# Pool-engine zeroing of the two adjacency window buffers before the epoch-by-epoch adjacency build, with the matching waits in the move-out loop

A Trainium2 kernel in raw Bass, reviewed for correctness before it was run.

## The reference

~~~python
import numpy as np
import jax
import jax.numpy as jnp
def _softmax(x, axis=-1):
    return jax.nn.softmax(x, axis=axis)
def _gelu(x):
    return jax.nn.gelu(x, approximate=True)
def _silu(x):
    return jax.nn.silu(x)
def _sigmoid(x):
    return jax.nn.sigmoid(x)
def _layernorm(x, axis=-1, eps=1e-05):
    m = jnp.mean(x, axis=axis, keepdims=True)
    v = jnp.var(x, axis=axis, keepdims=True)
    return (x - m) / jnp.sqrt(v + eps)
def _scatter_add(tgt, idx, src, axis=0):
    return tgt.at[idx].add(src)
def _segment_sum(src, seg, n):
    return jax.ops.segment_sum(src, seg, n)
kernel_name = 'mk_gnn_preln_d4_gnn_r32_c1ab6c'
def setup_inputs(seed: int=0):
    np.random.seed(seed)
    _w = jnp.asarray
    def _rec_inputs():
        import jax
        import jax.numpy as jnp
        _gk = jax.random.key(seed)
        x = -0.0003713 + 1 * jax.random.normal(jax.random.fold_in(_gk, 1), (3125, 128), jnp.float32)
        _s = jax.random.randint(jax.random.fold_in(_gk, 2), (50000,), 0, 3125, jnp.int32)
        _d = jax.random.randint(jax.random.fold_in(_gk, 3), (50000,), 0, 3125, jnp.int32)
        _loop = jnp.arange(3125, dtype=jnp.int32)
        src = jnp.concatenate([_s, _d, _loop])
        dst = jnp.concatenate([_d, _s, _loop])
        _o = jnp.argsort(dst, stable=True)
        src = src[_o]
        dst = dst[_o]
        edge_type_8 = jax.random.randint(jax.random.fold_in(_gk, 13), (103125,), 0, 8, jnp.int32)
        return (x, src, dst, edge_type_8)
    x, src, dst, edge_type_8 = _rec_inputs()
    def _L0_gnn_setup():
        import jax, jax.numpy as jnp
        import numpy as np
        N_NODES = 3125
        N_EDGES = 50000
        D_IN = 128
        D_OUT = 128
        EPS = 1e-05
        key = jax.random.key(seed)
        ks = jax.random.split(key, 5)
        x = jax.random.normal(ks[0], (N_NODES, D_IN), dtype=jnp.float32)
        edge_index = jax.random.randint(ks[1], (2, N_EDGES), 0, N_NODES, dtype=jnp.int64)
        scale = 1.0 / np.sqrt(D_IN)
        W_root = jax.random.normal(ks[2], (D_IN, D_OUT), dtype=jnp.float32) * scale
        W_rel = jax.random.normal(ks[3], (D_IN, D_OUT), dtype=jnp.float32) * scale
        b_rel = jax.random.normal(ks[4], (D_OUT,), dtype=jnp.float32) * 0.01
        gamma = jnp.ones((D_OUT,), dtype=jnp.float32)
        beta = jnp.zeros((D_OUT,), dtype=jnp.float32)
        return {'x': x, 'edge_index': edge_index, 'W_root': W_root, 'W_rel': W_rel, 'b_rel': b_rel, 'gamma': gamma, 'beta': beta}
    _L0_gnn_all = _L0_gnn_setup()
    _L0_gnn_in = {k: v for k, v in _L0_gnn_all.items() if k in ('W_root', 'W_rel', 'b_rel', 'gamma', 'beta')}
    del _L0_gnn_all
    def _L1_gnn_setup():
        import jax, jax.numpy as jnp
        import numpy as np
        N_NODES = 50000
        N_EDGES = 25000
        D_IN = 128
        D_HID = 128
        key = jax.random.key(seed)
        ks = jax.random.split(key, 9)
        s_in = 1.0 / np.sqrt(D_IN)
        s_hid = 1.0 / np.sqrt(D_HID)
        return {'x': jax.random.normal(ks[0], (N_NODES, D_IN), dtype=jnp.float32), 'W_self0': jax.random.normal(ks[1], (D_HID, D_IN), dtype=jnp.float32) * s_in, 'W_neigh0': jax.random.normal(ks[2], (D_HID, D_IN), dtype=jnp.float32) * s_in, 'b0': jnp.zeros((D_HID,), dtype=jnp.float32), 'W_self1': jax.random.normal(ks[3], (D_HID, D_HID), dtype=jnp.float32) * s_hid, 'W_neigh1': jax.random.normal(ks[4], (D_HID, D_HID), dtype=jnp.float32) * s_hid, 'b1': jnp.zeros((D_HID,), dtype=jnp.float32), 'edge_src': jax.random.randint(ks[5], (N_EDGES,), 0, N_NODES, dtype=jnp.int32), 'edge_dst': jax.random.randint(ks[6], (N_EDGES,), 0, N_NODES, dtype=jnp.int32)}
    _L1_gnn_all = _L1_gnn_setup()
    _L1_gnn_in = {k: v for k, v in _L1_gnn_all.items() if k in ('W_self0', 'W_neigh0', 'b0', 'W_self1', 'W_neigh1', 'b1')}
    del _L1_gnn_all
    def _L2_gnn_setup():
        import jax, jax.numpy as jnp
        import numpy as np
        N, E, DIM, HEADS = (1250, 20000, 128, 8)
        HD = DIM // HEADS
        NEG_SLOPE = 0.2
        key = jax.random.key(seed)
        ks = jax.random.split(key, 10)
        s = 1.0 / np.sqrt(DIM)
        return {'x': jax.random.normal(ks[0], (N, DIM), dtype=jnp.float32), 'edge_index': jax.random.randint(ks[1], (2, E), 0, N, dtype=jnp.int64), 'W_src': jax.random.normal(ks[2], (DIM, DIM), dtype=jnp.float32) * s, 'b_src': jnp.zeros((DIM,), dtype=jnp.float32), 'W_dst': jax.random.normal(ks[3], (DIM, DIM), dtype=jnp.float32) * s, 'b_dst': jnp.zeros((DIM,), dtype=jnp.float32), 'att': jax.random.normal(ks[4], (HEADS, HD), dtype=jnp.float32) * (1.0 / np.sqrt(HD)), 'bias_out': jnp.zeros((DIM,), dtype=jnp.float32), 'ln_gamma': jnp.ones((DIM,), dtype=jnp.float32), 'ln_beta': jnp.zeros((DIM,), dtype=jnp.float32)}
    _L2_gnn_all = _L2_gnn_setup()
    _L2_gnn_in = {k: v for k, v in _L2_gnn_all.items() if k in ('W_src', 'b_src', 'W_dst', 'b_dst', 'att', 'bias_out', 'ln_gamma', 'ln_beta')}
    del _L2_gnn_all
    def _L3_gnn_setup():
        import jax, jax.numpy as jnp
        import numpy as np
        N_ENT = 3125
        def _rgcn_layer(x, W, SW, b, src, dst, rel):
            xt = jnp.einsum('nd,rde->rne', x, W)
            msg = xt[rel, src]
            agg = jax.ops.segment_sum(msg, dst, num_segments=x.shape[0])
            return jax.nn.relu(agg + x @ SW + b)
        key = jax.random.key(seed)
        ks = jax.random.split(key, 8)
        d, R, E = (128, 8, 18750)
        scale = 1.0 / np.sqrt(d)
        return {'entity_emb': jax.random.normal(ks[0], (N_ENT, d), dtype=jnp.float32), 'w1': jax.random.normal(ks[1], (R, d, d), dtype=jnp.float32) * scale, 'sl1': jax.random.normal(ks[2], (d, d), dtype=jnp.float32) * scale, 'b1': jnp.zeros((d,), dtype=jnp.float32), 'w2': jax.random.normal(ks[3], (R, d, d), dtype=jnp.float32) * scale, 'sl2': jax.random.normal(ks[4], (d, d), dtype=jnp.float32) * scale, 'b2': jnp.zeros((d,), dtype=jnp.float32), 'edge_index': jax.random.randint(ks[5], (2, E), 0, N_ENT, dtype=jnp.int64), 'edge_type': jax.random.randint(ks[6], (E,), 0, R, dtype=jnp.int64)}
    _L3_gnn_all = _L3_gnn_setup()
    _L3_gnn_in = {k: v for k, v in _L3_gnn_all.items() if k in ('w1', 'sl1', 'b1', 'w2', 'sl2', 'b2')}
    del _L3_gnn_all
    return {'x': x, 'src': src, 'dst': dst, 'edge_type_8': edge_type_8, 'L0_gnn_W_root': _L0_gnn_in['W_root'], 'L0_gnn_W_rel': _L0_gnn_in['W_rel'], 'L0_gnn_b_rel': _L0_gnn_in['b_rel'], 'L0_gnn_gamma': _L0_gnn_in['gamma'], 'L0_gnn_beta': _L0_gnn_in['beta'], 'L1_gnn_W_self0': _L1_gnn_in['W_self0'], 'L1_gnn_W_neigh0': _L1_gnn_in['W_neigh0'], 'L1_gnn_b0': _L1_gnn_in['b0'], 'L1_gnn_W_self1': _L1_gnn_in['W_self1'], 'L1_gnn_W_neigh1': _L1_gnn_in['W_neigh1'], 'L1_gnn_b1': _L1_gnn_in['b1'], 'L2_gnn_W_src': _L2_gnn_in['W_src'], 'L2_gnn_b_src': _L2_gnn_in['b_src'], 'L2_gnn_W_dst': _L2_gnn_in['W_dst'], 'L2_gnn_b_dst': _L2_gnn_in['b_dst'], 'L2_gnn_att': _L2_gnn_in['att'], 'L2_gnn_bias_out': _L2_gnn_in['bias_out'], 'L2_gnn_ln_gamma': _L2_gnn_in['ln_gamma'], 'L2_gnn_ln_beta': _L2_gnn_in['ln_beta'], 'L3_gnn_w1': _L3_gnn_in['w1'], 'L3_gnn_sl1': _L3_gnn_in['sl1'], 'L3_gnn_b1': _L3_gnn_in['b1'], 'L3_gnn_w2': _L3_gnn_in['w2'], 'L3_gnn_sl2': _L3_gnn_in['sl2'], 'L3_gnn_b2': _L3_gnn_in['b2']}
def reference(x, src, dst, edge_type_8, L0_gnn_W_root, L0_gnn_W_rel, L0_gnn_b_rel, L0_gnn_gamma, L0_gnn_beta, L1_gnn_W_self0, L1_gnn_W_neigh0, L1_gnn_b0, L1_gnn_W_self1, L1_gnn_W_neigh1, L1_gnn_b1, L2_gnn_W_src, L2_gnn_b_src, L2_gnn_W_dst, L2_gnn_b_dst, L2_gnn_att, L2_gnn_bias_out, L2_gnn_ln_gamma, L2_gnn_ln_beta, L3_gnn_w1, L3_gnn_sl1, L3_gnn_b1, L3_gnn_w2, L3_gnn_sl2, L3_gnn_b2):
    import jax
    import jax.numpy as jnp
    def _L0_gnn_ref(x, edge_index, W_root, W_rel, b_rel, gamma, beta):
        import jax, jax.numpy as jnp
        import numpy as np
        N_NODES = 3125
        N_EDGES = 50000
        D_IN = 128
        D_OUT = 128
        EPS = 1e-05
        src = edge_index[0]
        dst = edge_index[1]
        aggr = jax.ops.segment_sum(x[src], dst, num_segments=x.shape[0])
        h = aggr @ W_rel + b_rel + x @ W_root
        mean = jnp.mean(h, axis=0)
        var = jnp.mean(jnp.square(h - mean), axis=0)
        h_norm = (h - mean) * jax.lax.rsqrt(var + EPS) * gamma + beta
        return jax.nn.relu(h_norm)
    def _L1_gnn_ref(x, W_self0, W_neigh0, b0, W_self1, W_neigh1, b1, edge_src, edge_dst):
        import jax, jax.numpy as jnp
        import numpy as np
        N_NODES = 50000
        N_EDGES = 25000
        D_IN = 128
        D_HID = 128
        N = x.shape[0]
        deg = jax.ops.segment_sum(jnp.ones(edge_dst.shape, dtype=x.dtype), edge_dst, num_segments=N)
        inv_deg = (1.0 / jnp.maximum(deg, 1.0))[:, None]
        def sage_conv(h, W_self, W_neigh, b):
            agg = jax.ops.segment_sum(h[edge_src], edge_dst, num_segments=N) * inv_deg
            return h @ W_self.T + agg @ W_neigh.T + b
        h = jax.nn.relu(sage_conv(x, W_self0, W_neigh0, b0))
        h = sage_conv(h, W_self1, W_neigh1, b1)
        return h
    def _L2_gnn_ref(x, edge_index, W_src, b_src, W_dst, b_dst, att, bias_out, ln_gamma, ln_beta):
        import jax, jax.numpy as jnp
        import numpy as np
        N, E, DIM, HEADS = (1250, 20000, 128, 8)
        HD = DIM // HEADS
        NEG_SLOPE = 0.2
        n = x.shape[0]
        loops = jnp.arange(n, dtype=edge_index.dtype)
        src = jnp.concatenate([edge_index[0], loops])
        dst = jnp.concatenate([edge_index[1], loops])
        xs = (x @ W_src + b_src).reshape(n, HEADS, HD)
        xd = (x @ W_dst + b_dst).reshape(n, HEADS, HD)
        e = xs[src] + xd[dst]
        e = jnp.where(e >= 0, e, NEG_SLOPE * e)
        logits = jnp.einsum('ehc,hc->eh', e, att)
        m = jax.ops.segment_max(logits, dst, num_segments=n)
        ex = jnp.exp(logits - m[dst])
        denom = jax.ops.segment_sum(ex, dst, num_segments=n)
        alpha = ex / denom[dst]
        msg = xs[src] * alpha[:, :, None]
        out = jax.ops.segment_sum(msg, dst, num_segments=n)
        out = out.reshape(n, DIM) + bias_out
        h = out + x
        mu = jnp.mean(h, axis=-1, keepdims=True)
        var = jnp.var(h, axis=-1, keepdims=True)
        h = (h - mu) / jnp.sqrt(var + 1e-05) * ln_gamma + ln_beta
        return jax.nn.gelu(h, approximate=False)
    def _L3_gnn_ref(entity_emb, w1, sl1, b1, w2, sl2, b2, edge_index, edge_type):
        import jax, jax.numpy as jnp
        import numpy as np
        N_ENT = 3125
        def _rgcn_layer(x, W, SW, b, src, dst, rel):
            xt = jnp.einsum('nd,rde->rne', x, W)
            msg = xt[rel, src]
            agg = jax.ops.segment_sum(msg, dst, num_segments=x.shape[0])
            return jax.nn.relu(agg + x @ SW + b)
        src, dst = (edge_index[0], edge_index[1])
        x = _rgcn_layer(entity_emb, w1, sl1, b1, src, dst, edge_type)
        x = _rgcn_layer(x, w2, sl2, b2, src, dst, edge_type)
        return x
    edge_index = jnp.stack([src, dst])
    h = jnp.maximum(_layernorm(x, axis=-1), 0.0)
    x = x + _L0_gnn_ref(h, edge_index, L0_gnn_W_root, L0_gnn_W_rel, L0_gnn_b_rel, L0_gnn_gamma, L0_gnn_beta)
    h = jnp.maximum(_layernorm(x, axis=-1), 0.0)
    x = x + _L1_gnn_ref(h, L1_gnn_W_self0, L1_gnn_W_neigh0, L1_gnn_b0, L1_gnn_W_self1, L1_gnn_W_neigh1, L1_gnn_b1, src, dst)
    h = jnp.maximum(_layernorm(x, axis=-1), 0.0)
    x = x + _L2_gnn_ref(h, edge_index, L2_gnn_W_src, L2_gnn_b_src, L2_gnn_W_dst, L2_gnn_b_dst, L2_gnn_att, L2_gnn_bias_out, L2_gnn_ln_gamma, L2_gnn_ln_beta)
    h = jnp.maximum(_layernorm(x, axis=-1), 0.0)
    x = x + _L3_gnn_ref(h, L3_gnn_w1, L3_gnn_sl1, L3_gnn_b1, L3_gnn_w2, L3_gnn_sl2, L3_gnn_b2, edge_index, edge_type_8)
    return x
_drawn_inputs = setup_inputs
def setup_inputs(seed=0):
    import zlib
    import numpy as np
    out = dict(_drawn_inputs(seed))
    spreads = {'L0_gnn_gamma': (1.0, 0.2),
     'L0_gnn_beta': (0.0, 0.1),
     'L1_gnn_b0': (0.0, 0.1),
     'L1_gnn_b1': (0.0, 0.1),
     'L2_gnn_b_src': (0.0, 0.1),
     'L2_gnn_b_dst': (0.0, 2.0),
     'L2_gnn_bias_out': (0.0, 0.1),
     'L2_gnn_ln_gamma': (1.0, 0.2),
     'L2_gnn_ln_beta': (0.0, 0.1),
     'L3_gnn_b1': (0.0, 0.449),
     'L3_gnn_b2': (0.0, 2.0)}
    factors = {'L0_gnn_b_rel': 64.0, 'L2_gnn_W_dst': 26.407}
    for name, (base, spread) in spreads.items():
        noise = np.random.default_rng([zlib.crc32(name.encode()), seed]).standard_normal(out[name].shape)
        drawn = base * np.exp(spread * noise) if base else spread * noise
        out[name] = jnp.asarray(drawn.astype(out[name].dtype))
    for name, factor in factors.items():
        out[name] = (out[name] * factor).astype(out[name].dtype)
    return out
~~~

## The kernel before

This version read memory that it had not written, or went out of bounds:

~~~text
RuntimeError: Attempt to read data for sbuf tensor adj_window0 (id: 82) accessed memory that's potentially conflicting with
  - digits (line 164, 
~~~

Parts that the change does not touch are left out, as marked.

~~~python
from contextlib import ExitStack
import concourse.bass as bass
from concourse import mybir
F32 = mybir.dt.float32
I32 = mybir.dt.int32
F16 = mybir.dt.float16
B16 = mybir.dt.bfloat16
ALU = mybir.AluOpType
ACT = mybir.ActivationFunctionType
AX = mybir.AxisListType
ENG = mybir.EngineType
P = 128
N = 3125
E = 103125
NT = -(-N // P)
NP = NT * P
LAST = N - (NT - 1) * P
ET = -(-E // P)
U = 13
IT = ET // U
BATCHES = ((0, 3), (3, 7), (7, 10), (10, U))
SPAN = ((0, 7), (7, U))
W = 4096 + P
R = 8
HEADS = 8
HD = P // HEADS
NCH = 8
CH = NP // NCH
EPS = 1e-5
BIG = 1e30
LEAD = 4
STRIDE = 512 - P
BANKS = 8
LASTFIRST = NP - P
HI = NT
WD = 4
CELLS = HI * WD
KT = 7
STEPS_OF = 19
SLOTS = STEPS_OF + 1
EPOCHS = 84
STEPS = EPOCHS * STEPS_OF
QUARTER = STEPS // 4
GROUP = 4
WINDOWS = EPOCHS // GROUP
SPANNED = GROUP * STEPS_OF + 1
CHUNK = 112
CHUNKS = 7
DST = CHUNK * WD
BLOCKS = CHUNK * CHUNKS
# ... lines 51 to 81 left out
def build(nc, a, out):
    with ExitStack() as ctx:
        def sem(name):
            return ctx.enter_context(nc.semaphore(name))
        def sb(name, shape, dt=F32):
            return ctx.enter_context(nc.sbuf_tensor(name, shape, dt))
        V = Lane(nc.vector, sem("s_dve"))
        A = Lane(nc.scalar, sem("s_act"))
        T = Lane(nc.tensor, sem("s_pe"))
        G = Lane(nc.gpsimd, sem("s_pool"))
# ... lines 92 to 104 left out
        START = 16
# ... lines 106 to 110 left out
        X = sb("X", [P, NT, P])
        H = sb("H", [P, NT, P])
        HT = sb("HT", [P, NP])
# ... lines 114 to 140 left out
        sums = ctx.enter_context(nc.psum_tensor("sums", [P, BANKS * 512], F32))
        pb = [sums[:, i * 512:(i + 1) * 512] for i in range(BANKS)]
        bank = sums[:, :].rearrange("p (j c) -> p j c", c=512)
        def dram(name, shape):
            return nc.dram_tensor(name, shape, F32, kind="Internal").ap()
# ... lines 146 to 162 left out
        def tmp(stack, name, shape, dt=F32):
            return stack.enter_context(nc.sbuf_tensor(name, shape, dt))
# ... lines 165 to 314 left out
        stepped = V.did(V.after().tensor_tensor(carry[:, 1:WINDOWS, 0], b0w[:, 1:WINDOWS, 0], b0w[:, 0:WINDOWS - 1, 0],
                                                ALU.subtract))
        V.did(V.after(dsts).scalar_tensor_tensor(out=quarters(rels), in0=quarters(bs[:, :]), scalar=-float(WD),
                                                 in1=bank[:, 4:8, 0:QUARTER], op0=ALU.mult, op1=ALU.add))
        V.did(V.after().tensor_scalar(inside, rels, 0.0, None, ALU.is_ge))
        V.did(V.after().scalar_tensor_tensor(out=inside, in0=rels, scalar=float(WD), in1=inside,
                                             op0=ALU.is_lt, op1=ALU.mult))
        V.did(V.after(looked).scalar_tensor_tensor(out=quarters(rels), in0=bank[:, 0:4, 0:QUARTER], scalar=float(WD),
                                                   in1=quarters(rels), op0=ALU.mult, op1=ALU.add))
        celled = V.did(V.after().scalar_tensor_tensor(out=cells[:, :, :].rearrange("p e k -> p (e k)"), in0=rels,
                                                      scalar=1.0, in1=inside, op0=ALU.add, op1=ALU.mult))
        T.need(idn, s_par.now(), celled)
        for j, n in enumerate(raw):
            tw = T.did(nc.tensor.transpose(pb[4][:, j * P:(j + 1) * P], wraw[n], ident[:, :]))
        A.need(tw)
        for j, n in enumerate(raw):
            A.did(nc.scalar.activation(Wt[n][:, :], pb[4][:, j * P:(j + 1) * P], ACT.Copy))
        wt_ready = A.now()
        V.did(V.after(am, s_par.now()).tensor_scalar(attm[:, :], attm[:, :], bcol["L2_att"][:, 0:1], None, ALU.mult))
        last_evac = {b: wt_ready for b in (4, 5, 6, 7)}
        rot = [0]
        def groups(per_bank=4):
            for g in range(0, NT, per_bank):
                b = 4 + rot[0] % 4
                rot[0] += 1
                yield b, list(range(g, min(g + per_bank, NT)))
        def turn(src_tiles, evac, *marks):
            T.need(*marks)
            for b, tiles in groups():
                T.need(last_evac[b])
                for j, t in enumerate(tiles):
                    m = T.did(nc.tensor.transpose(pb[b][:, j * P:(j + 1) * P], src_tiles(t), ident[:, :]))
                last_evac[b] = evac(pb[b][:, 0:len(tiles) * P], tiles, m)
        def product(terms, evac, *marks, per_bank=4):
            T.need(*marks)
            for b, tiles in groups(per_bank):
                T.need(last_evac[b])
                w = 512 // per_bank
                for j, t in enumerate(tiles):
                    for n, (lhs, rhs) in enumerate(terms):
                        m = nc.tensor.matmul(pb[b][:, j * w:(j + 1) * w], lhs[:, t * P:(t + 1) * P], rhs,
                                             start=(n == 0), stop=(n == len(terms) - 1))
                    m = T.did(m)
                last_evac[b] = evac(pb[b][:, 0:len(tiles) * w], tiles, m)
        def tiles_of(arr, tiles):
            return arr[:, tiles[0]:tiles[-1] + 1, :].rearrange("p t d -> p (t d)")
        def cols_of(arr, tiles):
            return arr[:, tiles[0] * P:(tiles[-1] + 1) * P]
        def to(dst, view, func=ACT.Copy):
            def evac(ps, tiles, m):
                A.need(m)
                return A.did(nc.scalar.activation(view(dst, tiles), ps, func))
            return evac
        def add_to_x(ps, tiles, m):
            V.after(m)
            xv = tiles_of(X, tiles)
            return V.did(nc.vector.tensor_tensor(xv, xv, ps, ALU.add))
        def plus_row(dst, row, then=None):
            def evac(ps, tiles, m):
                V.after(m)
                w = row.shape[1]
                rb = row[:, :].unsqueeze(1).to_broadcast([P, len(tiles), w])
                m = V.did(nc.vector.tensor_tensor(dst[:, tiles[0]:tiles[-1] + 1, :],
                                                  ps.rearrange("p (t d) -> p t d", d=w), rb, ALU.add))
                return then(tiles, m) if then else m
            return evac
        def plus_own(ps, tiles, m):
            V.after(m)
            m = V.did(nc.vector.tensor_tensor(tiles_of(H, tiles), ps, tiles_of(B1, tiles), ALU.add))
            A.did(A.after(m).activation(tiles_of(H, tiles), tiles_of(H, tiles), ACT.Relu))
            return m
        def bc(col):
            return col.unsqueeze(2).to_broadcast([P, NT, P])
        def normalise(src, dst):
            V.did(V.after().tensor_reduce(st["sum"][:, :], src[:, :, :], AX.X, ALU.add))
            V.did(V.after().tensor_scalar(st["mean"][:, :], st["sum"][:, :], 1.0 / P, None, ALU.mult))
            m = V.did(V.after().tensor_tensor(dst[:, :, :], src[:, :, :], bc(st["mean"][:, :]), ALU.subtract))
            m = A.did(A.after(m).activation(B1[:, :, :], dst[:, :, :], ACT.Square))
            V.did(V.after(m).tensor_reduce(st["var"][:, :], B1[:, :, :], AX.X, ALU.add))
            m = V.did(V.after().tensor_scalar(st["var"][:, :], st["var"][:, :], 1.0 / P, EPS, ALU.mult, ALU.add))
            m = A.did(A.after(m).activation(st["sd"][:, :], st["var"][:, :], ACT.Sqrt))
            return V.did(V.after(m).reciprocal(st["rstd"][:, :], st["sd"][:, :]))
        def pre_norm():
            normalise(X, H)
            return V.did(V.after().scalar_tensor_tensor(out=H[:, :, :], in0=H[:, :, :], scalar=0.0,
                                                        in1=bc(st["rstd"][:, :]), op0=ALU.max, op1=ALU.mult))
        s_tab = Dma(sem("s_tab"))
        def batch_of(k):
            return next(b for b, (lo, hi) in enumerate(BATCHES) if lo <= k < hi)
        def one_hot(k, col):
            return nc.vector.tensor_scalar(hot[:, k, :], iota[:, :], rel[:, bass.ds(col, 1)], None, ALU.is_equal)
        def first_hots():
            for k in range(LEAD):
                one_hot(k, k).then_inc(hot_n, 1)
        def first_nodes(eng, tile):
            row = d0row[0:1, tile // U, 0:U]
            return nc.values_load_multi_w_load_instructions(row, engines=(eng,), min_val=0, max_val=N)[1]
        def add_window(k, i, first, base, mmbase, n):
            nc.vector.wait_ge(mm_n, mmbase + i * U + (k + 1))
            nc.vector.wait_ge(add_n, base + i * U + k)
            av = acc[:, 0:n, bass.ds(first, P)]
            pv = pb[k % 4][:, 0:n * P].rearrange("p (a w) -> p a w", a=n)
            nc.vector.tensor_tensor(av, av, pv, ALU.add).then_inc(add_n, 1)
        def bank_free(k, i, base):
            nc.tensor.wait_ge(add_n, base + i * U + (k - 3 if k else 0))
        def slot(t):
            return (rows if t % (2 * U) < U else win)[:, t % U, :]
        def slot_sem(t):
            return (s_row if t % (2 * U) < U else s_odd)[t % U]
        def round_hots(i):
            return (hot, pbc)[i % 2]
        def zeros_into_banks(start, stop):
            for j in range(BANKS):
                w = 1 if stop else 512
                m = nc.tensor.matmul(pb[j][:, 0:w], zeros[:, 0:P], zeros[:, 0:w], start=start, stop=stop)
            return T.did(m)
        def clear_banks():
            T.need(A.now(), V.now())
            return zeros_into_banks(start=True, stop=False)
        def sum_in_banks(table, index, ready):
            hots0, summed0 = cnt[hots_n], cnt[summed_n]
            got0 = {s: cnt[s] for s in (*s_row, *s_odd)}
            def gather_rows_of_tiles():
                nc.gpsimd.wait_ge(*tabled)
                nc.gpsimd.wait_ge(*ready)
                nc.gpsimd.wait_ge(mm_n, cnt[mm_n])
                for t in range(ET):
                    nc.gpsimd.wait_ge(summed_n, summed0 + max(0, t - 2 * U + 1))
                    nc.gpsimd.indirect_dma_start(
                        slot(t), None, table[:, :],
                        bass.IndirectOffsetOnAxis(ap=index[:, t:t + 1], axis=0)).then_inc(slot_sem(t), 16)
            def compare_rounds():
                nc.vector.wait_ge(mm_n, cnt[mm_n])
                nc.vector.wait_ge(summed_n, summed0)
                for i in range(IT):
                    if i > 1:
                        nc.vector.wait_ge(summed_n, summed0 + (i - 1) * U)
                    for k in range(U):
                        t = i * U + k
                        made = nc.vector.tensor_scalar(round_hots(i)[:, k, :], iota[:, :], rel[:, t:t + 1], None,
                                                       ALU.is_equal)
                    made.then_inc(hots_n, 1)
            def places(i):
                return nc.values_load_multi_w_load_instructions(
                    offrow[0:1, i, 0:U], engines=(ENG.PE,), min_val=0, max_val=BANKS * 512 - P,
                    skip_runtime_bounds_check_because="clamped on the chip")[1]
            def add_tiles():
                nc.tensor.wait_ge(*placed)
                place = places(0)
                for i in range(IT):
                    nc.tensor.wait_ge(hots_n, hots0 + i + 1)
                    for k in range(U):
                        t = i * U + k
                        nc.tensor.wait_ge(slot_sem(t), got0[slot_sem(t)] + 16 * (t // (2 * U) + 1))
                        nc.tensor.matmul(sums[:, bass.ds(place[k], P)], slot(t), round_hots(i)[:, k, :],
                                         start=False, stop=False).then_inc(summed_n, 1)
                    if i < IT - 1:
                        place = places(i + 1)
            gather_rows_of_tiles()
            compare_rounds()
            add_tiles()
            closed = zeros_into_banks(start=False, stop=True)
            cnt[hots_n] += IT
            cnt[summed_n] += ET
            for s in (*s_row, *s_odd):
                cnt[s] += 16 * (IT // 2)
            return closed
        def own_into_banks(w):
            clear_banks()
            for j in range(BANKS):
                lo = j * STRIDE
                n = STRIDE if j < BANKS - 1 else 512
                nc.tensor.matmul(pb[j][:, 0:n], Wt[w][:, :], HT[:, lo:lo + n], start=False, stop=False)
        def relu_of_banks(dst, bias, done):
            b = bcol[bias][:, 0:1]
            head = dst[:, STRIDE:BANKS * STRIDE].rearrange("p (j c) -> p j c", c=STRIDE)[:, :, 0:P]
            A.did(A.after(done).activation(head, bank[:, 0:BANKS - 1, STRIDE:512], ACT.Identity, bias=b))
            A.did(nc.scalar.activation(dst[:, 0:P], pb[0][:, 0:P], ACT.Relu, bias=b))
            mid = dst[:, 0:(BANKS - 1) * STRIDE].rearrange("p (j c) -> p j c", c=STRIDE)[:, :, P:STRIDE]
            A.did(nc.scalar.activation(mid, bank[:, 0:BANKS - 1, P:STRIDE], ACT.Relu, bias=b))
            t = A.did(nc.scalar.activation(dst[:, (BANKS - 1) * STRIDE + P:NP], pb[BANKS - 1][:, P:512], ACT.Relu, bias=b))
            m = V.did(V.after(t).tensor_tensor(head, head, bank[:, 1:BANKS, 0:P], ALU.add))
            return A.did(A.after(m).activation(head, head, ACT.Relu))
        early.close()
        V.need(s_x.now())
        h = pre_norm()
        build = ExitStack()
        filled = [tmp(build, f"adj_window{j}", [P, SPANNED * CELLS]) for j in (0, 1)]
        hot_lo = [tmp(build, f"hot_lo{j}", [P, P, STEPS_OF], F16) for j in (0, 1)]
        hot_cell = [tmp(build, f"hot_cell{j}", [P, STEPS_OF, CELLS], F16) for j in (0, 1)]
        ehot_n, estep_n, ebuilt_n, eout_n = sem("s_epoch_hots"), sem("s_epoch_steps"), sem("s_epoch_built"), sem("s_epoch_out")
        s_adj = sem("s_adj_stored")
        def compare_epochs():
            V.after()
            for e in range(EPOCHS):
                if e > 1:
                    nc.vector.wait_ge(estep_n, e - 1)
                nc.vector.tensor_tensor(hot_lo[e % 2][:, :, :], iota_lo[:, :, :],
                                        los[:, e, :].unsqueeze(1).to_broadcast([P, P, STEPS_OF]), ALU.is_equal)
                nc.vector.tensor_tensor(hot_cell[e % 2][:, :, :],
                                        iota_cell[:, :].unsqueeze(1).to_broadcast([P, STEPS_OF, CELLS]),
                                        cells[:, e, :].unsqueeze(2).to_broadcast([P, STEPS_OF, CELLS]),
                                        ALU.is_equal).then_inc(ehot_n, 1)
        def count_edges():
            T.need(stepped, A.now())
            for e in range(EPOCHS):
                half = sums[:, (e % 2) * 2048:(e % 2 + 1) * 2048]
                place = nc.values_load_multi_w_load_instructions(
                    steprow[0:1, e, 0:SLOTS], engines=(ENG.PE,), min_val=0, max_val=(SPANNED - 1) * CELLS,
                    skip_runtime_bounds_check_because="made on the chip from counts")[1]
                place = [nc.s_assert_within(v, 0, 2048 - CELLS, skip_runtime_bounds_check_because="made on the chip")
                         for v in place[:STEPS_OF]] + [place[STEPS_OF]]
                if e > 1:
                    nc.tensor.wait_ge(eout_n, e - 1)
                for j in range(4):
                    nc.tensor.matmul(half[:, j * 512:j * 512 + SLOTS // 4 * CELLS], zeros[:, 0:P],
                                     zeros[:, 0:SLOTS // 4 * CELLS], start=True, stop=False)
                nc.tensor.wait_ge(ehot_n, e + 1)
                for k in range(STEPS_OF):
                    m = nc.tensor.matmul(half[:, bass.ds(place[k], CELLS)], hot_lo[e % 2][:, :, k], hot_cell[e % 2][:, k, :],
                                         start=False, stop=False)
                m.then_inc(estep_n, 1)
                if e:
                    nc.tensor.wait_ge(eout_n, e)
                    nc.tensor.matmul(half[:, 0:CELLS], ident[:, :],
                                     filled[(e - 1) // GROUP % 2][:, bass.ds(place[STEPS_OF], CELLS)],
                                     start=False, stop=False)
                for j in range(4):
                    m = nc.tensor.matmul(half[:, j * 512:j * 512 + 1], zeros[:, 0:P], zeros[:, 0:1], start=False, stop=True)
                m.then_inc(ebuilt_n, 1)
        def move_out():
            A.need(stepped)
            for w in range(WINDOWS):
                at = nc.values_load_multi_w_load_instructions(
                    epochrow[0:1, w, 0:GROUP], engines=(ENG.Activation,), min_val=0,
                    max_val=(SPANNED - SLOTS) * CELLS, skip_runtime_bounds_check_because="made on the chip from counts")[1]
                if w > 1:
                    nc.scalar.wait_ge(s_adj, 16 * (w - 1))
                for g in range(GROUP):
                    e = w * GROUP + g
                    nc.scalar.wait_ge(ebuilt_n, e + 1)
                    if e:
                        nc.scalar.wait_ge(eout_n, e)
                    nc.scalar.activation(
                        filled[w % 2][:, bass.ds(at[g], SLOTS * CELLS)].rearrange("p (a c) -> p a c", a=4),
                        bank[:, (e % 2) * 4:(e % 2) * 4 + 4, 0:SLOTS // 4 * CELLS], ACT.Copy).then_inc(eout_n, 1)
        def store_windows():
            nc.sync.wait_ge(*stepped)
            for w in range(WINDOWS):
                first = nc.sync.value_load(windowrow[0:1, w:w + 1], min_val=0, max_val=KT * P * CELLS)
                nc.sync.wait_ge(eout_n, GROUP * (w + 1))
                if w:
                    nc.sync.wait_ge(s_adj, 16 * w)
                nc.sync.dma_start(adj[:, bass.ds(first, SPANNED * CELLS)], filled[w % 2][:, :]).then_inc(s_adj, 16)
        compare_epochs()
        count_edges()
        move_out()
        store_windows()
        T.need((ebuilt_n, EPOCHS))
        A.need((eout_n, EPOCHS))
        V.need((estep_n, EPOCHS), (eout_n, EPOCHS))
        build.close()
        dense.close()
        dense = ExitStack()
        held = [tmp(dense, f"adj_chunk{j}", [P, CHUNK, HI, WD]) for j in (0, 1)]
        AT = tmp(dense, "sumsT", [P, NP])
        dsum = tmp(dense, "degree_parts", [P, CHUNK, WD])
        s_held = [Dma(sem("s_chunk0")), Dma(sem("s_chunk1"))]
        nc.sync.wait_ge(s_adj, 16 * WINDOWS)
        nc.sync.wait_ge(eout_n, EPOCHS)
        nc.sync.wait_ge(ehot_n, EPOCHS)
        nc.sync.wait_ge(ebuilt_n, EPOCHS)
        def load_chunk(c, b, *marks):
            for mark in marks:
                nc.sync.wait_ge(*mark)
            s_held[b].did(nc.sync.dma_start(held[b][:, :, :, :].rearrange("p b h w -> p (b h w)"),
                                            adj[:, c * CHUNK * CELLS:(c + 1) * CHUNK * CELLS]))
        def aggregate(order, first, tables, drained, evict, beside=None):
            for n, c in enumerate(order):
                b = (first + n) % 2
                T.need(s_held[b].now(), drained[n % 2])
                ps = pb[n % 2][:, 0:DST]
                for hi in range(HI):
                    m = nc.tensor.matmul(ps.rearrange("p (b w) -> p b w", w=WD), tables[:, hi, :], held[b][:, :, hi, :],
                                         start=(hi == 0), stop=(hi == HI - 1))
                m = T.did(m)
                extra = beside(c, b) if beside else m
                if n + 2 < len(order):
                    load_chunk(order[n + 2], b, m, extra)
                drained[n % 2] = evict(c, ps, m)
            return drained
        def dst_of(t, c):
            return t[:, c * DST:(c + 1) * DST]
        def keep(c, ps, m):
            A.need(m)
            return A.did(nc.scalar.activation(dst_of(AT, c), ps, ACT.Copy))
        def keep_mean(c, ps, m):
            V.need(m)
            return V.did(nc.vector.tensor_tensor(dst_of(AT, c), ps, dst_of(invdeg, c), ALU.mult))
        def degrees(c, b):
            V.after(s_held[b].now())
            m = V.did(nc.vector.tensor_reduce(dsum[:, :, :], held[b][:, :, :, :].rearrange("p b h w -> p b w h"), AX.X, ALU.add))
            T.need(m, V.now())
            t = T.did(nc.tensor.matmul(pb[2][:, 0:DST], ones[:, :], dsum[:, :, :].rearrange("p b w -> p (b w)"),
                                       start=True, stop=True))
            V.did(V.after(t).tensor_scalar(dst_of(invdeg, c), pb[2][:, 0:DST], 1.0, None, ALU.max))
            V.did(V.after().reciprocal(dst_of(invdeg, c), dst_of(invdeg, c)))
            return m
        load_chunk(0, 0)
        load_chunk(1, 1)
        turn(lambda t: H[:, t, :], to(HT, cols_of), h)
        V.did(V.after().memset(AT[:, BLOCKS * WD:NP], 0.0))
        A.need(V.now())
        drained = aggregate(range(CHUNKS), 0, H, [A.now(), A.now()], keep, degrees)
        load_chunk(0, 1, T.now(), V.now())
        summed = A.now()
        nc.vector.wait_ge(*s_in.now())
        V.did(V.after().scalar_tensor_tensor(out=relidx[:, 0:ET], in0=relidx[:, 0:ET], scalar=float(NP),
                                             in1=srcs[:, 0:ET], op0=ALU.mult, op1=ALU.add))
        V.did(V.after().tensor_scalar(d0[:, 0:ET], d0[:, 0:ET], float(LASTFIRST), None, ALU.min))
        V.did(V.after().tensor_tensor(rel[:, 0:ET], rel[:, 0:ET].bitcast(I32), d0[:, 0:ET], ALU.subtract))
        tabled = V.did(V.after().tensor_copy(d0row[0:1, :, 0:U], d0[0:1, 0:ET + U].rearrange("p (i k) -> p i k", k=U)))
        place, firsts = offrow[0:1, :, 0:U], d0row[0:1, :, 0:U]
        V.did(V.after().tensor_scalar(place, firsts, float(STRIDE), None, ALU.is_ge))
        for j in range(2, BANKS):
            V.did(V.after().scalar_tensor_tensor(out=place, in0=firsts, scalar=float(j * STRIDE),
                                                 in1=place, op0=ALU.is_ge, op1=ALU.add))
        placed = V.did(V.after().scalar_tensor_tensor(out=place, in0=place, scalar=float(P),
                                                      in1=firsts, op0=ALU.mult, op1=ALU.add))
        for c in range(NCH):
            b = 4 + c % 4
            T.need(last_evac[b], A.now(), summed)
            s = slice(c * CH, (c + 1) * CH)
            nc.tensor.matmul(pb[b][:, 0:CH], Wt["L0_rel"][:, :], AT[:, s], start=True, stop=False)
            m = T.did(nc.tensor.matmul(pb[b][:, 0:CH], Wt["L0_root"][:, :], HT[:, s], start=False, stop=True))
            A.need(m)
            last_evac[b] = A.did(nc.scalar.activation(B1T[:, s], pb[b][:, 0:CH], ACT.Identity,
                                                      bias=bcol["L0_b_rel"][:, 0:1]))
        uT = B1T[:, 0:N]
        V.did(V.after(A.now()).tensor_reduce(bn["sum"][:, :], uT, AX.X, ALU.add))
        V.did(V.after().tensor_scalar(bn["mean"][:, :], bn["sum"][:, :], 1.0 / N, None, ALU.mult))
        m = V.did(V.after().tensor_scalar(B1T[:, :], B1T[:, :], bn["mean"][:, 0:1], None, ALU.subtract))
        m = A.did(A.after(m, T.now()).activation(HT[:, 0:N], uT, ACT.Square))
        V.did(V.after(m).tensor_reduce(bn["ss"][:, :], HT[:, 0:N], AX.X, ALU.add))
        m = V.did(V.after().tensor_scalar(bn["var"][:, :], bn["ss"][:, :], 1.0 / N, EPS, ALU.mult, ALU.add))
        m = A.did(A.after(m).activation(bn["sd"][:, :], bn["var"][:, :], ACT.Sqrt))
        V.did(V.after(m).reciprocal(bn["rstd"][:, :], bn["sd"][:, :]))
        m = V.did(V.after().tensor_tensor(bn["scale"][:, :], bn["rstd"][:, :], bcol["L0_gamma"][:, :], ALU.mult))
        m = A.did(A.after(m).activation(HT[:, :], B1T[:, :], ACT.Relu, bias=bcol["L0_beta"][:, 0:1],
                                        scale=bn["scale"][:, 0:1]))
        turn(lambda t: HT[:, t * P:(t + 1) * P], add_to_x, m)
        h = pre_norm()
        A.need(T.now())
        turn(lambda t: H[:, t, :], to(HT, cols_of), h)
        T.need(h)
        drained = aggregate((6, 0, 1, 2, 3, 4, 5), 0, H, [A.now(), A.now()], keep_mean)
        mean = V.now()
        load_chunk(0, 0, T.now())
        def relu_rows(tiles, m):
            A.did(A.after(m).activation(tiles_of(H, tiles), tiles_of(H, tiles), ACT.Relu))
            return m
        product([(AT, Wt["L1_n0"][:, :]), (HT, Wt["L1_s0"][:, :])], plus_row(H, bfull["L1_b0"], relu_rows), mean)
        A.need(T.now())
        turn(lambda t: H[:, t, :], to(HT, cols_of), A.now())
        V.did(V.after(T.now()).tensor_tensor(X[:, :, :], X[:, :, :],
                                             bfull["L1_b1"][:, :].unsqueeze(1).to_broadcast([P, NT, P]), ALU.add))
        T.need(A.now())
        drained = aggregate((5, 0, 1, 2, 3, 4, 6), 0, H, [A.now(), A.now()], keep_mean)
        mean = V.now()
        product([(AT, Wt["L1_n1"][:, :]), (HT, Wt["L1_s1"][:, :])], add_to_x, mean)
        h = pre_norm()
        A.need(T.now())
        turn(lambda t: H[:, t, :], to(HT, cols_of), h)
        V.need(T.now())
        dense.close()
        acc = sb("acc", [P, 2, W])
        buffers = sb("edge_buffers", [P, 4, U, P])
        rows = buffers[:, 0]
        hot = buffers[:, 1]
        win = buffers[:, 2]
        pbc = buffers[:, 3]
        hotT = pbc
        stage = [b[:, 0:R, :] for b in (rows, hot, win, pbc)]
        rl = sb("rl", [P, 3, P])
        lk = sb("lk", [P, 3, P])
        lgs = sb("lgs", [P, U * HEADS])
        prob = sb("prob", [P, U, HEADS])
        lg = sb("lg", [P, ET, HEADS])
        fst = sb("fst", [P, ET])
        lst = sb("lst", [P, ET])
        dstr = {n: sb("dstr_" + n, [P, ET], I32) for n in ("own", "prev", "next")}
        car = sb("car", [P, 2 * HEADS])
        cs = sb("cs", [HEADS, 4, P])
        AT = acc[:, 0, 0:NP]
        DG = acc[:, 1, 0:NP]
        both = acc[:, :, :].rearrange("p a w -> p (a w)")[:, 0:NT * 2 * P].rearrange("p (t d) -> p t d", d=2 * P)
        s_dstr = Dma(sem("s_dstr"))
        nc.sync.wait_ge(*T.now())
        nc.sync.wait_ge(*V.now())
        for n in ("own", "prev", "next"):
            s_dstr.did(nc.sync.dma_start(dstr[n][:, :], a["dst_" + n]))
        V.need(T.now())
        product([(HT, w_sd[:, :])], plus_row(both, b_sd), A.now(), per_bank=2)
        nc.sync.wait_ge(*V.now())
        s_tab.did(nc.sync.dma_start(xs_t.rearrange("(t p) d -> p t d", p=P), both[:, :, 0:P]))
        t2 = s_tab.did(nc.sync.dma_start(xd_t[0:NP, :].rearrange("(t p) d -> p t d", p=P), both[:, :, P:2 * P]))
        for q, s in enumerate((*s_save, s_lgout)):
            lo, hi = q * P // (len(s_save) + 1), (q + 1) * P // (len(s_save) + 1)
            nc.sync.dma_start(xd_t[NP + lo:NP + hi, :], ones[lo:hi, :]).then_inc(s, 16)
            cnt[s] += 16
            nc.sync.wait_ge(s, cnt[s])
        tab = s_tab.now()
        TS = [k % 2 for k in range(U - 1)] + [2]
        TB = [(0, 1, 5)[s] for s in TS]
        EB = [(2, 3, 6)[s] for s in TS]
        def load_window(k, tile):
            first = nc.sync.value_load(d0[0:1, bass.ds(tile, 1)], min_val=0, max_val=N)
            return nc.sync.dma_start(win[:, k, :], xd_t[bass.ds(first, P), :])
        nc.gpsimd.wait_ge(*tab)
        nc.sync.wait_ge(*tab)
        nc.tensor.wait_ge(*A.now())
        with nc.allow_non_contiguous_dma(reason="window rows"):
            for k in range(U):
                load_window(k, k).then_inc(s_win[k], 16)
                cnt[s_win[k]] += 16
        V.after()
        first_hots()
# ... lines 742 to 756 left out
        for t in range(ET):
            k = t % U
            b = batch_of(k)
            if t >= U and k == BATCHES[b][0]:
                nc.gpsimd.wait_ge(s_save[b], cnt[s_save[b]] + (t // U) * 16)
            nc.gpsimd.indirect_dma_start(
                rows[:, k, :], None, xs_t[:, :],
                bass.IndirectOffsetOnAxis(ap=srcs[:, t:t + 1], axis=0)).then_inc(s_row[k], 16)
        for i in range(IT):
# ... lines 766 to 778 left out
            for k in range(U):
# ... lines 780 to 800 left out
                nc.vector.wait_ge(rl_n, base[rl_n] + n0 + (k + 1))
                nc.vector.wait_ge(lg_n, base[lg_n] + n0 + (k - 1 if k > 1 else 0))
                nc.vector.scalar_tensor_tensor(out=lk[:, TS[k], :], in0=pb[EB[k]][:, 0:P], scalar=0.2,
                                               in1=rl[:, TS[k], :], op0=ALU.mult, op1=ALU.add).then_inc(lk_n, 1)
# ... lines 805 to 833 left out
        def scan(v, f, heads, backward):
            turned = slice(None, None, -1) if backward else slice(None)
            fs = f[:, turned]
            for vs in [v[:, turned, h] for h in range(HEADS)] if heads else [v[:, turned]]:
                V.did(V.after().tensor_tensor_scan(vs, fs, vs, -BIG, ALU.add, ALU.max))
            V.did(V.after().tensor_tensor_scan(fs, fs, fs, 0.0, ALU.min, ALU.min))
        def carry(v, f, backward):
            e = ET - 1 if not backward else 0
            V.did(V.after().tensor_copy(car[:, 0:HEADS], v[:, e, :]))
            m = V.did(V.after().tensor_copy(car[:, HEADS:2 * HEADS], f[:, e:e + 1].to_broadcast([P, HEADS])))
# ... lines 844 to 849 left out
            if backward:
                m = V.did(V.after().tensor_copy(cs[:, 3, 0:P - 1], cs[:, 0, 1:P]))
            else:
                m = V.did(V.after().tensor_copy(cs[:, 3, 1:P], cs[:, 0, 0:P - 1]))
            T.need(m)
# ... lines 855 to 868 left out
        m = V.did(V.after(again).tensor_tensor(lv, l2, lv, ALU.subtract))
        nc.gpsimd.wait_ge(*scanned)
        nc.gpsimd.memset(acc[:, :, 0:NP + P], 0.0).then_inc(add_n, 1)
        cnt[add_n] += 1
        m = A.did(A.after(m).activation(lv, lv, ACT.Exp))
# ... lines 874 to 883 left out
        for k in range(U):
            nc.gpsimd.wait_ge(s_win[k], cnt[s_win[k]])
        def load_edges(g, it):
            lo, hi = SPAN[g]
# ... lines 888 to 900 left out
        def attend(i, load_next):
            for g in (0, 1):
                lo, hi = SPAN[g]
                w = hi - lo
                nc.gpsimd.wait_ge(s_xe[g], base[s_xe[g]] + i * 16)
                nc.gpsimd.wait_ge(s_lp[g], base[s_lp[g]] + i * 16)
                nc.gpsimd.wait_ge(mm_n, base[mm_n] + i * U + (hi - U))
                pg = prob[:, lo:hi, :].rearrange("p k h -> p (k h)").unsqueeze(2).to_broadcast([P, w * HEADS, HD])
                nc.gpsimd.tensor_tensor(win[:, lo:hi, :].rearrange("p k (h c) -> p (k h) c", c=HD),
                                        rows[:, lo:hi, :].rearrange("p k (h c) -> p (k h) c", c=HD),
                                        pg, ALU.mult).then_inc(msg_n, 1)
# ... lines 912 to 980 left out
        def relation_tables(*marks):
            T.need(*marks)
            for t in range(NT):
                sl = t % len(stage)
                for half in (0, 1):
# ... lines 986 to 991 left out
                    if half == 0:
                        A.need(m, s_rt[sl].now())
                        last_evac[b] = ma = A.did(nc.scalar.activation(dst, pb[b][:, :], ACT.Copy))
                    else:
                        V.need(m, s_rt[sl].now())
                        last_evac[b] = mv = V.did(nc.vector.tensor_copy(dst, pb[b][:, :]))
# ... lines 998 to 1001 left out
            for s in s_rt[1:]:
                nc.gpsimd.wait_ge(*s.now())
            V.need(s_rt[1].now(), s_rt[3].now())
            return s_rt[0].now()
# ... lines 1006 to 1031 left out
def kernel(**inputs):
# ... lines 1033 to 1056 left out
    aps = {n: nc.dram_tensor("in_" + n, v.shape, mybir.dt.from_np(v.dtype), kind="ExternalInput").ap()
           for n, v in arrays.items()}
    out = nc.dram_tensor("out", (N, P), F32, kind="ExternalOutput").ap()
# ... lines 1060 to 1063 left out
~~~

## The change

The adjacency build copies each epoch's counts from PSUM into part of one of two window buffers, then stores the whole window to DRAM. This version clears both buffers once on the Pool engine, so that every stored column has a defined value even where no epoch wrote it. The Pool engine first waits for the Vector, Tensor and Scalar work that used the same SBUF under the closed `early` stack. The Scalar engine waits for the matching clear before it first fills each buffer, and from the third window on it keeps the existing wait on the DRAM store.

~~~diff
--- before.py
+++ after.py
@@ -501,8 +501,10 @@
         build = ExitStack()
         filled = [tmp(build, f"adj_window{j}", [P, SPANNED * CELLS]) for j in (0, 1)]
         hot_lo = [tmp(build, f"hot_lo{j}", [P, P, STEPS_OF], F16) for j in (0, 1)]
         hot_cell = [tmp(build, f"hot_cell{j}", [P, STEPS_OF, CELLS], F16) for j in (0, 1)]
+        G.need(V.now(), T.now(), A.now())
+        wiped = [G.did(nc.gpsimd.memset(filled[j][:, :], 0.0)) for j in (0, 1)]
         ehot_n, estep_n, ebuilt_n, eout_n = sem("s_epoch_hots"), sem("s_epoch_steps"), sem("s_epoch_built"), sem("s_epoch_out")
         s_adj = sem("s_adj_stored")
         def compare_epochs():
             V.after()
@@ -547,9 +549,11 @@
             for w in range(WINDOWS):
                 at = nc.values_load_multi_w_load_instructions(
                     epochrow[0:1, w, 0:GROUP], engines=(ENG.Activation,), min_val=0,
                     max_val=(SPANNED - SLOTS) * CELLS, skip_runtime_bounds_check_because="made on the chip from counts")[1]
-                if w > 1:
+                if w < 2:
+                    nc.scalar.wait_ge(*wiped[w])
+                else:
                     nc.scalar.wait_ge(s_adj, 16 * (w - 1))
                 for g in range(GROUP):
                     e = w * GROUP + g
                     nc.scalar.wait_ge(ebuilt_n, e + 1)
~~~

## The check

The check is the build for the chip, then a run in the instruction-level simulator with its race detector on. The run must end, and the outputs must be finite and agree with the reference within bounds. The ways it can end:

A. it passes
B. a data race: two accesses to the same memory (SBUF, PSUM or DRAM) that nothing orders, a PSUM bank conflict among them
C. a semaphore race: a wait that different increments can meet, or an increment or clear that is not ordered with a wait and can change what the wait sees
D. deadlock or hang: instructions wait on each other for ever, whether the build finds the cycle, the simulator stops, or the run times out
E. NaN or inf turns up in an output or on the way
F. wrong values: finite, but they differ from the reference by more than the check allows
G. a read of memory that was never written or still holds another tile's data, or an access out of bounds
H. the build refuses the kernel: no space, an operand or instruction that the hardware rules do not allow, or a check of the builder such as low-precision accumulation
I. the chip stops the program with an error

## The review, before the run

**The clear itself.** A window holds `SPANNED` = 77 blocks of 100 columns. The four epochs write 20 slots each at `at[g]`, so columns after the last epoch's slots may never be written, yet `store_windows` reads `filled[w % 2][:, :]` whole. The two memsets cover all 7700 columns of both buffers, which closes the reported read.

**Clear against earlier owners.** `G.need(V.now(), T.now(), A.now())` follows `pre_norm`. Its last Vector op waits on Scalar, and Scalar had waited on the weight transposes. Loads consumed by those engines are ordered too. No earlier instruction waits on Pool's new work, so there is no cycle.

**Clear against later users.** Scalar waits `wiped[0]` and `wiped[1]` at w = 0 and 1. Tensor's carry read and the store both wait on `eout_n`, which follows. Safe.

**Window reuse.** At w ≥ 2 Scalar waits for `s_adj` ≥ 16(w−1), so stores 0 to w−2 have landed. Sync waits 16w before store w, so one store is in flight and overlapping DRAM windows land in order. Stale tails in reused windows are finite. The next window begins at most 76 blocks later and rewrites them.

**Hot buffers.** Vector waits `estep_n` ≥ e−1 before reusing parity e%2, which is epoch e−2 finished. Safe.

**PSUM halves inside the loop.** Before epoch e starts its half, Tensor waits `eout_n` ≥ e−1, so epoch e−2 has been moved. The carry needs `eout_n` ≥ e. The zeroing matmuls open 500 columns in each of four banks, and the largest slot start is 3·512+400 = 1936, within 1948. Safe.

**PSUM on leaving the loop.** This place deserves the least trust. The last epoch is e = 83, so its half is 1, which is banks 4 to 7. Tensor's last waits on the move-out are `eout_n` ≥ 82 and then ≥ 83, which cover epochs 0 to 82 only.

Scalar starts the epoch 83 copy once `ebuilt_n` reaches 84. It reads `bank[:, (e % 2) * 4:(e % 2) * 4 + 4, 0:SLOTS // 4 * CELLS]`, which is banks 4 to 7, and brings `eout_n` to 84.

After the loop Tensor waits only on its own count, `T.need((ebuilt_n, EPOCHS))`. The waits for `eout_n` = 84 go to Scalar, Vector and Sync, not to Tensor.

Tensor's next work is `turn(lambda t: H[:, t, :], to(HT, cols_of), h)`. `groups()` starts at bank 4. The marks are `h`, from the earlier `pre_norm`, and `last_evac[4]`, still `wt_ready` from the weight transposes. `move_out` never updates `last_evac`. All these marks are already satisfied.

So the transposes into `pb[4]`, and then 5, 6 and 7, are unordered against Scalar's read of the same banks and columns. Both become ready on the same event. The Trainium skill's PSUM page says that a Tensor write meeting a Scalar read in one bank and quadrant is a collision, with no arbitration. A race detector should report the pair.

**A second, weaker doubt.** The memset of `AT[:, BLOCKS * WD:NP]` uses `V.after()`, and Vector has waited on `eout_n` but not on `s_adj`. If those bytes overlay a window buffer, the memset races with one of the last two stores. The hidden allocation sizes decide this.

**Coverage, shapes and numerics.** 806 tiles plus about 784 blocks fit 1596 steps if steps merge tile and block boundaries. The last window then reaches past block 784, so chunk loads should read written DRAM. Counts are small integers, exact in fp16 one-hots with fp32 accumulation. The Pool memset is on fp32 SBUF, and a similar one on `acc` appears later. The new code allocates nothing.

Chances: A 11%, B 76%, C 2%, D 2%, E 1%, F 3%, G 3%, H 1%, I 1%.

Forecast: B

## The result

The version failed with a data race.

~~~text
PsumBankConflict: PSUM bank conflict (core 0): Activation READ(sums) and the earlier PE WRITE(sums) both use PSUM bank 4, partitions 0-31, and nothing orders them: the earlier instruction is PE instruction #2499 and engine Activation is only synchronized with PE instructions through #2495. Two engines may not access one 2048-byte PSUM bank within the same 32-partition quadrant at the same time, reads included and whether or not their bytes overlap (here partitions 0-127 on PE and 0-127 on Activation): the bank is one single-ported RAM per partition and the hardware does not arbitrate. On trn2 the NEFF runs to completion and NRT reports TRAINIUM_NC_ERROR_TYPE_PSUM_COLLISION (NRT_EXEC_COMPLETED_WITH_ERR, code 1004), a colliding read can return corrupted data and a colliding Activation or DVE write is mostly dropped; measured for every pairing of a PE write, an Activation read or write and a DVE read or write in one block, clean across quadrants and across banks. Order the two with a semaphore wait, or put them on different banks. (neuron-cc's scheduler fences such pairs, in a pass concourse does not run; Tile serializes the accesses to each PSUM bank.)
Prior Instruction I-16140 :  PE Matmult out=[dt.float32@sums_set+2432:[[4096, 128], [1, 128]]] in=[dt.float32@ident_set:[[128, 128], [1, 128]], dt.float32@H_set+384:[[3200, 128], [1, 128]]] start_tensor_calc=True stop_tensor_calc=True is_transpose=True tile_size=(128, 128) tile_position=(0, 0)  update:S[s_pe]++1
Current Instruction I-15830 : ACT Activation out=[dt.float32@adj_window0_set:R[Activation_tmp_15828][[7700, 128], [1, 2000]]] in=[dt.float32@sums_set+2048:[[4096, 128], [512, 4], [1, 500]], 0, 1, 0] func=ActivationFunctionType.Copy  update:S[s_epoch_out]++1
~~~

## The repair

A later version passed the same check. Against the failing version:

~~~diff
--- before.py
+++ after.py
@@ -568,19 +568,19 @@
                 first = nc.sync.value_load(windowrow[0:1, w:w + 1], min_val=0, max_val=KT * P * CELLS)
                 nc.sync.wait_ge(eout_n, GROUP * (w + 1))
                 if w:
                     nc.sync.wait_ge(s_adj, 16 * w)
                 nc.sync.dma_start(adj[:, bass.ds(first, SPANNED * CELLS)], filled[w % 2][:, :]).then_inc(s_adj, 16)
         compare_epochs()
         count_edges()
         move_out()
         store_windows()
-        T.need((ebuilt_n, EPOCHS))
+        T.need((ebuilt_n, EPOCHS), (eout_n, EPOCHS))
         A.need((eout_n, EPOCHS))
         V.need((estep_n, EPOCHS), (eout_n, EPOCHS))
         build.close()
         dense.close()
         dense = ExitStack()
         held = [tmp(dense, f"adj_chunk{j}", [P, CHUNK, HI, WD]) for j in (0, 1)]
         AT = tmp(dense, "sumsT", [P, NP])
         dsum = tmp(dense, "degree_parts", [P, CHUNK, WD])
         s_held = [Dma(sem("s_chunk0")), Dma(sem("s_chunk1"))]
@@ -667,19 +667,19 @@
         m = A.did(A.after(m).activation(HT[:, :], B1T[:, :], ACT.Relu, bias=bcol["L0_beta"][:, 0:1],
                                         scale=bn["scale"][:, 0:1]))
         turn(lambda t: HT[:, t * P:(t + 1) * P], add_to_x, m)
         h = pre_norm()
         A.need(T.now())
         turn(lambda t: H[:, t, :], to(HT, cols_of), h)
         T.need(h)
         drained = aggregate((6, 0, 1, 2, 3, 4, 5), 0, H, [A.now(), A.now()], keep_mean)
         mean = V.now()
-        load_chunk(0, 0, T.now())
+        load_chunk(0, 1, T.now())
         def relu_rows(tiles, m):
             A.did(A.after(m).activation(tiles_of(H, tiles), tiles_of(H, tiles), ACT.Relu))
             return m
         product([(AT, Wt["L1_n0"][:, :]), (HT, Wt["L1_s0"][:, :])], plus_row(H, bfull["L1_b0"], relu_rows), mean)
         A.need(T.now())
         turn(lambda t: H[:, t, :], to(HT, cols_of), A.now())
         V.did(V.after(T.now()).tensor_tensor(X[:, :, :], X[:, :, :],
                                              bfull["L1_b1"][:, :].unsqueeze(1).to_broadcast([P, NT, P]), ALU.add))
         T.need(A.now())
~~~

## Which parts matter

Each of these was run through the same check:

- only the part of the repair at lines 577 to 577 (from `T.need((ebuilt_n, EPOCHS))`) of the failing version: gave wrong values ("output 0 (3125, 128): relative error 2.422e-02 (under 2e-2 is asked for); farthest at (657, 36): 68.64482116699219 for 62.58198928833008")
- only the part of the repair at lines 676 to 676 (from `load_chunk(0, 0, T.now())`) of the failing version: failed with a data race, as before

## Why

The race lies at the exit of the epoch loop, in lines the change did not touch. `EPOCHS` is 84, so the last epoch is e = 83 and its half is `e % 2` = 1, which is PSUM banks 4 to 7. In `count_edges` Tensor waits for `eout_n` ≥ e − 1 and then ≥ e. At e = 83 that proves copies 0 to 82 complete, but not copy 83.

After the loops comes `T.need((ebuilt_n, EPOCHS))`. Tensor's own last matmul raises that count, so the line says nothing about Scalar. The waits for `(eout_n, EPOCHS)` go to Scalar, Vector and Sync.

Tensor then reaches `turn(lambda t: H[:, t, :], to(HT, cols_of), h)`. `rot` is still 0, so `groups()` yields bank 4 with tiles 0 to 3. `last_evac[4]` is still `wt_ready`, because `move_out` never records its reads there. `h` is also long done.

The message fits this exactly. The Scalar instruction reads `sums` from column 2048, four runs of 500 columns, which is the odd half. It writes `adj_window0` and raises `s_epoch_out`. Windows have four epochs, so 80 to 83 are w = 20, which uses window 0. Copy 81 is excluded by the wait for `eout_n` ≥ 83, which leaves copy 83. The Tensor instruction writes column 2432 = 2048 + 3·128 from `H` at 384, which is j = 3, t = 3 of the first group. The tool lists it as the earlier of the two, so in this run transposes had entered bank 4 before epoch 83 was copied out.

The clear on Pool did not create the race. The preceding version stopped at the uninitialised read.

The first part of the repair, `T.need((ebuilt_n, EPOCHS), (eout_n, EPOCHS))`, removes the race. Only Scalar's 84 copies raise `eout_n`, so 84 means copy 83 has finished. This is a real ordering. It makes no cycle: copy 83 waits for `ebuilt_n` = 84, which Tensor has already issued, for Scalar's own earlier copies, and for the stores up to window 18, and none of these needs anything that Tensor issues later.

The second part has nothing to do with the race: alone, it failed with the race as before. It cures a separate fault that the race hid. The second `aggregate` takes (6, 0, 1, 2, 3, 4, 5) with buffer n % 2, so it ends with chunk 5 in buffer 0 and chunk 4 in buffer 1. The third takes (5, 0, 1, …): it wants chunk 5 in buffer 0 and chunk 0 in buffer 1. `load_chunk(0, 0, T.now())` overwrites chunk 5 and leaves chunk 4 in buffer 1. Destinations 2240 to 2687 are then summed with chunk 0, and destinations 0 to 447 with chunk 4. `load_chunk(0, 1, T.now())` puts it right.

With only the first part, the run gave relative error 2.422e-02 against 2e-2. With both it passed, so both are needed. The farthest element, node 657, lies outside the two ranges. The later layers pass messages along edges, so spread is the likely account, but no run isolates it.

## On a chip

The race can do harm on a chip: the Trainium skill's PSUM page says that a Tensor write meeting a Scalar read in one bank and quadrant is not arbitrated, ends with status 1004 and can give the reader wrong data. By the code, transposes that land before the copy also replace epoch 83's counts in the stored adjacency. The wrong chunk buffer would give wrong values on a chip as well, since that rests on the code's arithmetic alone and needs no timing.

## The review in hindsight

The review named the race correctly. The deciding step was to follow the PSUM halves past the last trip: Tensor's waits "cover epochs 0 to 82 only", and `turn` starts at bank 4 with `last_evac` still at `wt_ready`. The message shows that pair of engines and that bank.

It missed the second fault. "The last window then reaches past block 784, so chunk loads should read written DRAM" asked whether the DRAM was written, but never which `held` buffer each chunk lands in. It was left unchecked that each `load_chunk` before an `aggregate` fills the buffer that the next order expects. Listing b = n % 2 for the orders (6, 0, 1, 2, 3, 4, 5) and (5, 0, 1, 2, 3, 4, 6) would have shown buffer 0 overwritten and chunk 0 wanted in buffer 1. The earlier `load_chunk(0, 1, T.now(), V.now())` offers the contrast. The choice of B as the first failure is unaffected, because the race stops the run before any output is compared.

The doubt about the `AT` memset against the last stores was not borne out: the repaired version leaves that line alone and passes.

## What to carry to other kernels

When a loop alternates halves of PSUM, check the exit as well as the steady state: the engine that next writes those banks must be ordered after the last consumer's read, and a wait on that engine's own count is no substitute. Bookkeeping such as `last_evac` leaves a bank open to any reader that is neither recorded in it nor ordered in some other way. Where chunks stay in two buffers from one pass to the next, write out which chunk each buffer holds at the end of a pass and compare it with the next pass's order. A cured early failure can expose a race, and a cured race can expose wrong values, so keep tracing past the first fault.
